# Input projection on 32-column weight slices in place of reordered Wx tiles, FFN contractions issued as two 64-row halves, and a retuned prologue

A Trainium2 kernel in Tile, reviewed for correctness before it was run.

## The reference

~~~python
import numpy as np
import jax
import jax.numpy as jnp
def _softmax(x, axis=-1):
    return jax.nn.softmax(x, axis=axis)
def _gelu(x):
    return jax.nn.gelu(x, approximate=True)
def _silu(x):
    return jax.nn.silu(x)
def _sigmoid(x):
    return jax.nn.sigmoid(x)
def _layernorm(x, axis=-1, eps=1e-05):
    m = jnp.mean(x, axis=axis, keepdims=True)
    v = jnp.var(x, axis=axis, keepdims=True)
    return (x - m) / jnp.sqrt(v + eps)
def _scatter_add(tgt, idx, src, axis=0):
    return tgt.at[idx].add(src)
def _segment_sum(src, seg, n):
    return jax.ops.segment_sum(src, seg, n)
kernel_name = 'mk_adaln_ffn_d1_seqx_r4_59272d'
def setup_inputs(seed: int=0):
    np.random.seed(seed)
    _w = jnp.asarray
    def _rec_inputs():
        import jax
        import jax.numpy as jnp
        _rk = jax.random.key(seed)
        x = -0.000125 + 0.9999 * jax.random.normal(jax.random.fold_in(_rk, 1), (32, 64, 256), jnp.float32)
        _lenS = 64 - jax.random.randint(jax.random.fold_in(_rk, 7), (32,), 0, max(1, 64 // 4) + 1, jnp.int32)
        _lenS2 = 64 - jax.random.randint(jax.random.fold_in(_rk, 8), (32,), 0, max(1, 64 // 4) + 1, jnp.int32)
        cond_1024 = -0.00493535 + 1.00056 * jax.random.normal(jax.random.fold_in(_rk, 11), (32, 256), jnp.float32)
        return (x, cond_1024)
    x, cond_1024 = _rec_inputs()
    def _L0_cond_setup():
        import jax, jax.numpy as jnp
        import numpy as np
        import math
        N, T, D, H = (64, 128, 256, 256)
        def lstm_forward(x, h0, Wx, Wh, b):
            Hd = h0.shape[1]
            xW = jnp.einsum('ntd,dg->ntg', x, Wx) + b
            c0 = jnp.zeros_like(h0)
            def step(carry, xw_t):
                prev_h, prev_c = carry
                a = xw_t + prev_h @ Wh
                i = jax.nn.sigmoid(a[:, :Hd])
                f = jax.nn.sigmoid(a[:, Hd:2 * Hd])
                o = jax.nn.sigmoid(a[:, 2 * Hd:3 * Hd])
                g = jnp.tanh(a[:, 3 * Hd:])
                next_c = f * prev_c + i * g
                next_h = o * jnp.tanh(next_c)
                return ((next_h, next_c), next_h)
            (_, _), hs = jax.lax.scan(step, (h0, c0), jnp.swapaxes(xW, 0, 1))
            return jnp.swapaxes(hs, 0, 1)
        key = jax.random.key(seed)
        k1, k2, k3, k4 = jax.random.split(key, 4)
        x = jax.random.normal(k1, (N, T, D), dtype=jnp.float32)
        h0 = jax.random.normal(k2, (N, H), dtype=jnp.float32)
        Wx = jax.random.normal(k3, (D, 4 * H), dtype=jnp.float32) / math.sqrt(D)
        Wh = jax.random.normal(k4, (H, 4 * H), dtype=jnp.float32) / math.sqrt(H)
        b = jnp.zeros((4 * H,), dtype=jnp.float32)
        return {'x': x, 'h0': h0, 'Wx': Wx, 'Wh': Wh, 'b': b}
    _L0_cond_all = _L0_cond_setup()
    _L0_cond_in = {k: v for k, v in _L0_cond_all.items() if k in ('Wx', 'Wh', 'b')}
    del _L0_cond_all
    def _L0_ffn_setup():
        import jax, jax.numpy as jnp
        import numpy as np
        import math
        D_IN = 256
        FEATURES = (1024, 1024, 256)
        BATCH, SEQ = (8, 512)
        def _conn_dense(kernel_bool, x):
            w = jnp.where(kernel_bool, jnp.float32(1.0), jnp.float32(-1.0))
            return x @ w
        key = jax.random.key(seed)
        kx, kk0, kk1, kk2 = jax.random.split(key, 4)
        x = jax.random.normal(kx, (BATCH, SEQ, D_IN), dtype=jnp.float32)
        k0 = jax.random.randint(kk0, (2 * D_IN, FEATURES[0]), 0, 2).astype(jnp.bool_)
        k1 = jax.random.randint(kk1, (FEATURES[0], FEATURES[1]), 0, 2).astype(jnp.bool_)
        k2 = jax.random.randint(kk2, (FEATURES[1], FEATURES[2]), 0, 2).astype(jnp.bool_)
        s0 = jnp.asarray(1.0 / math.sqrt(2 * D_IN), dtype=jnp.float32)
        s1 = jnp.asarray(1.0 / math.sqrt(FEATURES[0]), dtype=jnp.float32)
        s2 = jnp.asarray(1.0 / math.sqrt(FEATURES[1]), dtype=jnp.float32)
        return {'x': x, 'k0': k0, 'k1': k1, 'k2': k2, 's0': s0, 's1': s1, 's2': s2}
    _L0_ffn_all = _L0_ffn_setup()
    _L0_ffn_in = {k: v for k, v in _L0_ffn_all.items() if k in ('k0', 'k1', 'k2', 's0', 's1', 's2')}
    del _L0_ffn_all
    return {'x': x, 'cond_1024': cond_1024, 'L0_cond_Wx': _L0_cond_in['Wx'], 'L0_cond_Wh': _L0_cond_in['Wh'], 'L0_cond_b': _L0_cond_in['b'], 'L0_ffn_k0': _L0_ffn_in['k0'], 'L0_ffn_k1': _L0_ffn_in['k1'], 'L0_ffn_k2': _L0_ffn_in['k2'], 'L0_ffn_s0': _L0_ffn_in['s0'], 'L0_ffn_s1': _L0_ffn_in['s1'], 'L0_ffn_s2': _L0_ffn_in['s2']}
def reference(x, cond_1024, L0_cond_Wx, L0_cond_Wh, L0_cond_b, L0_ffn_k0, L0_ffn_k1, L0_ffn_k2, L0_ffn_s0, L0_ffn_s1, L0_ffn_s2):
    import jax
    import jax.numpy as jnp
    def _L0_cond_ref(x, h0, Wx, Wh, b):
        import jax, jax.numpy as jnp
        import numpy as np
        import math
        N, T, D, H = (64, 128, 256, 256)
        def lstm_forward(x, h0, Wx, Wh, b):
            Hd = h0.shape[1]
            xW = jnp.einsum('ntd,dg->ntg', x, Wx) + b
            c0 = jnp.zeros_like(h0)
            def step(carry, xw_t):
                prev_h, prev_c = carry
                a = xw_t + prev_h @ Wh
                i = jax.nn.sigmoid(a[:, :Hd])
                f = jax.nn.sigmoid(a[:, Hd:2 * Hd])
                o = jax.nn.sigmoid(a[:, 2 * Hd:3 * Hd])
                g = jnp.tanh(a[:, 3 * Hd:])
                next_c = f * prev_c + i * g
                next_h = o * jnp.tanh(next_c)
                return ((next_h, next_c), next_h)
            (_, _), hs = jax.lax.scan(step, (h0, c0), jnp.swapaxes(xW, 0, 1))
            return jnp.swapaxes(hs, 0, 1)
        return lstm_forward(x, h0, Wx, Wh, b)
    def _L0_ffn_ref(x, k0, k1, k2, s0, s1, s2):
        import jax, jax.numpy as jnp
        import numpy as np
        import math
        D_IN = 256
        FEATURES = (1024, 1024, 256)
        BATCH, SEQ = (8, 512)
        def _conn_dense(kernel_bool, x):
            w = jnp.where(kernel_bool, jnp.float32(1.0), jnp.float32(-1.0))
            return x @ w
        h = jnp.concatenate([x, -x], axis=-1)
        h = s0 * _conn_dense(k0, h)
        h = jax.nn.relu(h) * 2
        h = s1 * _conn_dense(k1, h)
        h = jax.nn.relu(h) * 2
        h = s2 * _conn_dense(k2, h)
        return h
    x = x + _L0_ffn_ref(_L0_cond_ref(x, cond_1024, L0_cond_Wx, L0_cond_Wh, L0_cond_b), L0_ffn_k0, L0_ffn_k1, L0_ffn_k2, L0_ffn_s0, L0_ffn_s1, L0_ffn_s2)
    return x
_drawn_inputs = setup_inputs
def setup_inputs(seed=0):
    import zlib
    import numpy as np
    out = dict(_drawn_inputs(seed))
    spreads = {'L0_cond_b': (0.0, 0.1)}
    factors = {}
    for name, (base, spread) in spreads.items():
        noise = np.random.default_rng([zlib.crc32(name.encode()), seed]).standard_normal(out[name].shape)
        drawn = base * np.exp(spread * noise) if base else spread * noise
        out[name] = jnp.asarray(drawn.astype(out[name].dtype))
    for name, factor in factors.items():
        out[name] = (out[name] * factor).astype(out[name].dtype)
    return out
~~~

## The kernel before

This version passed the check below.

~~~python
from collections import deque
from contextlib import ExitStack
import concourse.bass as bass
import concourse.tile as tile
from concourse import mybir
from concourse.bass import ts
from concourse._compat import with_exitstack
F32 = mybir.dt.float32
F32R = mybir.dt.float32r
U8 = mybir.dt.uint8
AF = mybir.ActivationFunctionType
ALU = mybir.AluOpType
PSUM = bass.MemoryType.PSUM
@with_exitstack
def lstm_ffn(ctx: ExitStack, tc: tile.TileContext, x, cond, wx_d, wh_d, b_d, k0_d, k1_d, k2_d, s0_d, s1_d, s2_d, out):
    nc = tc.nc
    P = 128
    N, T, D = x.shape
    H = cond.shape[1]
    G = 4 * H
    NQ = 4
    HQ = H // NQ
    F0 = k0_d.shape[1]
    F1 = k1_d.shape[1]
    FC0, FC1 = F0 // P, F1 // P
    NM = G // P
    SB = 16
    NB = T // SB
    TB = SB * N
    SH = 4
    PER_STEP = 12
    LAG = SB + 1
    WARM_UP = 8
    const = ctx.enter_context(tc.tile_pool(name="const", bufs=1))
    xpool = ctx.enter_context(tc.tile_pool(name="x", bufs=4))
    gpool = ctx.enter_context(tc.tile_pool(name="xg", bufs=NB))
    apool = ctx.enter_context(tc.tile_pool(name="act", bufs=24))
    hpool = ctx.enter_context(tc.tile_pool(name="hist", bufs=2))
    cell = ctx.enter_context(tc.tile_pool(name="cell", bufs=2))
    upool = ctx.enter_context(tc.tile_pool(name="bits", bufs=4))
    ps_g = ctx.enter_context(tc.tile_pool(name="ps_g", bufs=2, space=PSUM))
    ps_f = ctx.enter_context(tc.tile_pool(name="ps_f", bufs=4, space=PSUM))
    ps_o = ctx.enter_context(tc.tile_pool(name="ps_o", bufs=2, space=PSUM))
    ctx.enter_context(tc.manual_schedule())
    def act(shape, dtype, name):
        return apool.tile(shape, dtype, tag="act", name=name)
    xq = {}
    def load_x(i, half, engines):
        t = xq[i, half] = xpool.tile([P, SB // 2, HQ], F32, tag="x", name=f"x{i}_{half}")
        t0 = i * SB + half * (SB // 2)
        for q in range(NQ):
            engines[q % len(engines)].dma_start(
                out=t[q * N : (q + 1) * N], in_=x[:, t0 : t0 + SB // 2, ts(q, HQ)]
            )
    small = const.tile([P, 96], F32, name="small")
    b_raw, bias = small[:, :32], small[:, 32:64]
    nc.vector.memset(b_raw, 0.0)
    wh = const.tile([P, 2, G], F32, name="wh")
    w0 = const.tile([P, 2, F0], F32R, name="w0")
    w1 = const.tile([P, FC0, F1], F32R, name="w1")
    w2 = const.tile([P, 2, FC1, P], F32R, name="w2")
    warm = const.tile([P, 40], F32, name="warm")
    nc.vector.memset(warm, 0.0)
    idle = const.tile([P, 512], mybir.dt.bfloat16, name="idle")
    nc.vector.memset(idle, 0.0)
    wx_rows = wx_d.rearrange("(q b j) g -> q j b g", q=NQ, b=2)
    wx_first = [act([P, 2, H], F32, f"wx_{g}") for g in range(2)]
    wx_rest = gpool.tile([P, 2, 2 * H], F32, tag="xg", name="wx_rest")
    wxf = wx_first + [wx_rest[:, :, ts(g, H)] for g in range(2)]
    def rows(t, q):
        return t[q * 32 : (q + 1) * 32]
    load_x(0, 0, [nc.sync, nc.scalar])
    for q in range(NQ):
        engine = (nc.sync, nc.scalar)[q % 2]
        engine.dma_start(out=rows(wx_first[0], q), in_=wx_rows[q, :, :, :H])
    load_x(0, 1, [nc.sync, nc.scalar])
    nc.scalar.activation(warm[:, 1:2], warm[:, :1], AF.Sigmoid)
    b_rows = b_d.rearrange("(g q b j) -> q g b j", g=4, q=NQ, b=2)
    for q in range(NQ):
        nc.gpsimd.dma_start(out=b_raw[q * 32 : q * 32 + NM], in_=b_rows[q])
    for q in range(NQ):
        nc.sync.dma_start(out=rows(wx_first[1], q), in_=wx_rows[q, :, :, ts(1, H)])
    for q in range(NQ):
        nc.sync.dma_start(out=rows(wx_rest, q), in_=wx_rows[q, :, :, 2 * H :])
    wh_rows = wh_d.rearrange("(q b j) g -> q j b g", q=NQ, b=2)
    for q in range(NQ):
        nc.sync.dma_start(out=rows(wh, q), in_=wh_rows[q])
    h_first = const.tile([P, HQ], F32, name="h_first")
    nc.gpsimd.dma_start(out=h_first, in_=cond.rearrange("n (q j) -> q n j", q=NQ))
    scales = []
    for i, s_d in enumerate((s0_d, s1_d, s2_d)):
        s = const.tile([P, 1], F32, name=f"s{i}")
        nc.gpsimd.dma_start(out=s, in_=s_d.partition_broadcast(P))
        scales.append(s)
    load_x(1, 0, [nc.sync])
    load_x(1, 1, [nc.sync])
    k0_rows = k0_d.rearrange("(s q b j) g -> s q j b g", s=2, q=NQ, b=2)
    k0_bits = []
    for i in range(2):
        t = act([P, 2, F0], U8, f"k0_{i}")
        for q in range(NQ):
            nc.sync.dma_start(out=rows(t, q), in_=k0_rows[i, q])
        k0_bits.append(t)
    sgn2, nsgn2, nsgn = [], [], []
    for i, s in enumerate(scales[:2]):
        g2 = const.tile([P, 1], F32, name=f"sgn2_{i}")
        nc.gpsimd.tensor_scalar(g2, s, 0.0, 4.0, ALU.is_ge, ALU.mult)
        nc.gpsimd.tensor_scalar(g2, g2, -2.0, 0.0, ALU.add, ALU.add)
        gn2 = const.tile([P, 1], F32, name=f"nsgn2_{i}")
        nc.gpsimd.tensor_scalar(gn2, g2, -1.0, 0.0, ALU.mult, ALU.add)
        gn = const.tile([P, 1], F32, name=f"nsgn_{i}")
        nc.gpsimd.tensor_scalar(gn, g2, -0.5, 0.0, ALU.mult, ALU.add)
        sgn2.append(g2)
        nsgn2.append(gn2)
        nsgn.append(gn)
    total = const.tile([P, 1], F32, name="total")
    nc.gpsimd.tensor_tensor(total, scales[0], sgn2[0], ALU.mult)
    nc.gpsimd.tensor_tensor(total, total, scales[1], ALU.mult)
    nc.gpsimd.tensor_tensor(total, total, sgn2[1], ALU.mult)
    nc.gpsimd.tensor_tensor(total, total, scales[2], ALU.mult)
    minus1 = const.tile([P, 1], F32, name="minus1")
    nc.gpsimd.memset(minus1, -1.0)
    k1_rows = k1_d.rearrange("(k p) f -> k p f", p=P)
    k2_rows = k2_d.rearrange("(k p) f -> p k f", p=P)
    bits = {}
    def load_bits(i):
        if i >= FC0 + 2:
            return
        t = bits[i] = upool.tile([P, 1024], U8, tag="bits", name=f"bits{i}")
        if i < FC0:
            nc.sync.dma_start(out=t, in_=k1_rows[i])
        else:
            nc.sync.dma_start(out=t.rearrange("p (k f) -> p k f", k=4), in_=k2_rows[:, ts(i - FC0, 4), :])
    def make_w0(k, half):
        cols = ts(half, F0 // 2)
        tmp = act([P, F0 // 2], F32, f"w0t{k}{half}")
        nc.scalar.activation(tmp, k0_bits[0][:, k, cols], AF.Identity, scale=sgn2[0])
        nc.vector.scalar_tensor_tensor(
            w0[:, k, cols], k0_bits[1][:, k, cols], nsgn2[0], tmp, ALU.mult, ALU.add
        )
    def make_w1(k):
        nc.scalar.activation(w1[:, k, :], bits[k], AF.Identity, bias=nsgn[1], scale=sgn2[1])
        load_bits(4 + k)
    def make_w2(k, m):
        nc.scalar.activation(
            w2[:, m, ts(k, 4)].rearrange("p k (q j) -> p k q j", q=NQ),
            bits[FC0 + k].rearrange("p (k q m j) -> p m k q j", k=4, q=NQ, m=2)[:, m],
            AF.Identity,
            bias=minus1,
            scale=2.0,
        )
    xT = {}
    def turn_x(i, half):
        full = act([P, SB // 2, 2, N], F32, f"xT{i}_{half}")
        nc.vector.transpose(
            full.rearrange("p t b n -> p (t b n)"), xq[i, half].rearrange("p t j -> p (t j)")
        )
        xT[i, half] = full
    wx = []
    def order_wx(g, copy):
        t = act([P, 2, 2, P], F32, f"wxo{g}")
        for k in range(2):
            copy(
                t[:, k].rearrange("p b (q j) -> p b q j", q=NQ),
                wxf[g][:, k, :].rearrange("p (q b j) -> p b q j", q=NQ, b=2),
            )
        wx.append(t)
    xg = {}
    def x_block(i):
        xg[i] = gpool.tile([P, SB, G // NQ], F32, tag="xg", name=f"xg{i}")
        side = 2 if i == 0 else 1
        for m0 in range(0, NM, side):
            ps = [ps_f.tile([P, 2, SB // 2, N], F32, tag="pf", name=f"px{i}_{m0 + j}") for j in range(side)]
            for half in range(2):
                for j in range(side):
                    g, b = divmod(m0 + j, 2)
                    for k in range(2):
                        nc.tensor.matmul(
                            ps[j][:, half],
                            wx[g][:, k, b, :],
                            xT[i, half][:, :, k, :],
                            start=(k == 0),
                            stop=(k == 1),
                            skip_group_check=True,
                        )
                        if k == 0:
                            yield 2
                    if half:
                        finish_x(i, m0 + j, ps[j])
                    yield 2
    def finish_x(i, m, p):
        out_t = xg[i]
        tmp = act([P, TB], F32, f"xb{i}_{m}")
        def turn(out_t=out_t, m=m, tmp=tmp):
            nc.vector.transpose(out_t[:, :, ts(m, 32)], tmp.rearrange("p (t n) -> p t n", n=N))
        def add_bias(m=m, p=p, tmp=tmp, turn=turn):
            nc.scalar.activation(
                tmp, p.rearrange("p h t n -> p (h t n)"), AF.Identity, bias=bias[:, m : m + 1]
            )
            on_vector(turn)
        on_scalar(add_bias)
    vector_queue, scalar_queue = deque(), deque()
    late = [False]
    def on_vector(f):
        vector_queue.append(f)
    def on_scalar(f):
        if late[0]:
            scalar_queue.append(f)
        else:
            f()
    def flush_vector(n=None):
        while vector_queue and n != 0:
            vector_queue.popleft()()
            n = None if n is None else n - 1
    wh_q = wh.rearrange("p k (g q j) -> p k q g j", g=4, q=NQ)
    hist, hparts = {}, {}
    def gates_from_h(t, hT):
        g = ps_g.tile([P, 4, HQ], F32, tag="gates", name=f"gates{t}")
        for k in range(2):
            for q in range(NQ):
                nc.tensor.matmul(
                    g[q * N : (q + 1) * N],
                    hT[:, k, :],
                    wh_q[:, k, q],
                    start=(k == 0),
                    stop=(k == 1),
                    skip_group_check=True,
                )
        return g
    def cell_step(t, g, c):
        a = cell.tile([P, 4, HQ], F32, tag="a", name=f"a{t}")
        nc.vector.tensor_tensor(
            a.rearrange("p g j -> p (g j)"), g.rearrange("p g j -> p (g j)"), xg[t // SB][:, t % SB, :], ALU.add
        )
        flush_vector()
        sig = cell.tile([P, 3, HQ], F32, tag="sig", name=f"sig{t}")
        nc.scalar.activation(sig, a[:, 0:3, :], AF.Sigmoid)
        cand = cell.tile([P, HQ], F32, tag="cand", name=f"cand{t}")
        nc.scalar.activation(cand, a[:, 3, :], AF.Tanh)
        while scalar_queue:
            scalar_queue.popleft()()
        kept = cell.tile([P, HQ], F32, tag="kept", name=f"kept{t}")
        nc.vector.tensor_mul(kept, sig[:, 1, :], c)
        new = cell.tile([P, HQ], F32, tag="new", name=f"new{t}")
        nc.vector.tensor_mul(new, sig[:, 0, :], cand)
        c = cell.tile([P, HQ], F32, tag="c", name=f"c{t}")
        nc.vector.tensor_add(c, kept, new)
        th = cell.tile([P, HQ], F32, tag="th", name=f"th{t}")
        nc.scalar.activation(th, c, AF.Tanh)
        h = cell.tile([P, HQ], F32, tag="h", name=f"h{t}")
        nc.vector.tensor_mul(h, sig[:, 2, :], th)
        i, s = divmod(t, SH)
        if s == 0:
            hist[i] = hpool.tile([P, 2, SH * N], F32, tag="hist", name=f"hist{i}")
        hT = hist[i][:, :, ts(s, N)]
        nc.vector.transpose(hT, h.rearrange("p (b j) -> p b j", b=2))
        return c, hT
    def split_h(i):
        b, s = divmod(i, SB // SH)
        if s == 0:
            hparts[b] = (
                hpool.tile([P, 2, TB], F32R, tag="hhi", name=f"hhi{b}"),
                hpool.tile([P, 2, TB], F32R, tag="hlo", name=f"hlo{b}"),
            )
        hi, lo = (p[:, :, ts(s, SH * N)] for p in hparts[b])
        full = hist.pop(i)
        nc.scalar.copy(hi, full)
        nc.vector.tensor_tensor(lo, full, hi, ALU.subtract)
    def evict(p, name):
        hi, lo = act([P, TB], F32R, f"{name}h"), act([P, TB], F32R, f"{name}l")
        nc.scalar.activation(hi, p, AF.Relu)
        on_vector(lambda: nc.vector.scalar_tensor_tensor(lo, p, 0.0, hi, ALU.max, ALU.subtract))
        return hi, lo
    def output(b, po):
        for half in range(2):
            o = act([P, SB // 2, 2, 32], F32, f"o{b}_{half}")
            for m in range(2):
                nc.vector.transpose(
                    o[:, :, m, :], po[m][:, ts(half, TB // 2)].rearrange("p (t n) -> p t n", n=N)
                )
                yield
            o = o.rearrange("p t m j -> p t (m j)")
            nc.vector.scalar_tensor_tensor(o, o, total, xq[b, half], ALU.mult, ALU.add)
            store(b, half, o, [nc.sync])
            yield
    def store(b, half, o, engines):
        t0 = b * SB + half * (SB // 2)
        for q in range(NQ):
            engines[q % len(engines)].dma_start(
                out=out[:, t0 : t0 + SB // 2, ts(q, HQ)], in_=o[q * N : (q + 1) * N]
            )
    def last_output(b, po, m, os):
        for half in range(2):
            if m == 0:
                os.append(act([P, SB // 2, 2, 32], F32, f"o{b}_{half}"))
            nc.vector.transpose(
                os[half][:, :, m, :], po[m][:, ts(half, TB // 2)].rearrange("p (t n) -> p t n", n=N)
            )
            o, res = os[half][:, :, m, :], xq[b, half][:, :, ts(m, 32)]
            if m == 0:
                nc.scalar.activation(o, o, AF.Identity, scale=total)
                nc.gpsimd.tensor_tensor(o, o, res, ALU.add)
            else:
                nc.vector.scalar_tensor_tensor(o, o, total, res, ALU.mult, ALU.add)
                store(b, half, os[half].rearrange("p t m j -> p t (m j)"), [nc.sync, nc.scalar])
    def ffn_block(b):
        hi, lo = hparts.pop(b)
        a0 = []
        for m in range(FC0):
            p = ps_f.tile([P, TB], F32, tag="pf", name=f"p0_{b}_{m}")
            for n, (k, a) in enumerate(((0, hi), (0, lo), (1, hi), (1, lo))):
                nc.tensor.matmul(p, w0[:, k, ts(m, P)], a[:, k, :], start=(n == 0), stop=(n == 3))
                if n < 3:
                    yield 1
            a0.append(evict(p, f"a0_{b}_{m}"))
            yield 1
        flush_vector()
        for half in range(2):
            load_x(b, half, [nc.sync])
        po = [ps_o.tile([P, TB], F32, tag="po", name=f"po{b}_{m}") for m in range(2)]
        a1, os = {}, []
        def layer2(pairs):
            for m, k in pairs:
                for n in range(2):
                    nc.tensor.matmul(
                        po[m], w2[:, m, k], a1[k][n], start=(k == 0 and n == 0), stop=(k == FC1 - 1 and n == 1)
                    )
                    yield 1
                if k == FC1 - 1 and b == NB - 1:
                    last_output(b, po, m, os)
        p1 = {}
        order = [(m, k) for ks in (range(0, 6), range(6, FC0)) for m in (0, 1) for k in ks]
        order += [(m, k) for m in range(2, FC1) for k in range(FC0)]
        for m, k in order:
            if k == 0:
                p1[m] = ps_f.tile([P, TB], F32, tag="pf", name=f"p1_{b}_{m}")
            for n in range(2):
                nc.tensor.matmul(
                    p1[m],
                    w1[:, k, ts(m, P)],
                    a0[k][n],
                    start=(k == 0 and n == 0),
                    stop=(k == FC0 - 1 and n == 1),
                )
                if not (k == FC0 - 1 and n == 1):
                    yield 1
            if k == FC0 - 1:
                flush_vector()
                a1[m] = evict(p1.pop(m), f"a1_{b}_{m}")
                yield 1
                if m >= 2 and m < FC1 - 1:
                    yield from layer2([(0, m - 2), (1, m - 2)])
        last = FC1 - 1
        yield from layer2([(0, last - 2), (0, last - 1), (1, last - 2)])
        flush_vector()
        yield from layer2([(0, last), (1, last - 1), (1, last)])
        if b < NB - 1:
            outputs.append(output(b, po))
    outputs = deque()
    p_idle = ps_f.tile([P, TB], F32, tag="pf", name="p_idle")
    for n in range(WARM_UP):
        nc.tensor.matmul(p_idle, idle[:, :P], idle, start=True, stop=True)
    turn_x(0, 0)
    order_wx(0, nc.vector.tensor_copy)
    turn_x(0, 1)
    nc.vector.transpose(bias, b_raw)
    order_wx(1, nc.scalar.copy)
    for i in range(4):
        load_bits(i)
    hT = const.tile([P, 2, N], F32, name="hT_first")
    c = cell.tile([P, HQ], F32, tag="c", name="c_first")
    nc.vector.memset(c, 0.0)
    then = {
        1: lambda: order_wx(2, nc.scalar.copy),
        3: lambda: order_wx(3, nc.scalar.copy),
        5: lambda: turn_x(1, 0),
        6: lambda: nc.vector.transpose(hT, h_first.rearrange("p (b j) -> p b j", b=2)),
        7: lambda: turn_x(1, 1),
    }
    n = 0
    for _ in x_block(0):
        if vector_queue:
            flush_vector()
            n += 1
            if n in then:
                then[n]()
    def fill():
        for i in range(1, NB):
            yield from x_block(i)
        for b in range(NB):
            yield from ffn_block(b)
    chores = deque()
    chores += [lambda k=k, h=h: make_w0(k, h) for k in range(2) for h in range(2)]
    chores += [lambda k=k: make_w1(k) for k in range(FC0)]
    chores += [lambda k=k, m=m: make_w2(k, m) for k in range(2) for m in range(2)]
    turns = {1: (2, 0), 3: (2, 1), 7: (3, 0), 9: (3, 1)}
    for i in (2, 3):
        for half in range(2):
            load_x(i, half, [nc.sync])
    work = fill()
    first = (NB - 1) * NM * 8
    done = 0
    for t in range(T):
        g = gates_from_h(t, hT)
        c, hT = cell_step(t, g, c)
        flush_vector()
        due = None
        if t in turns:
            turn_x(*turns[t])
        if chores and t % SH != SH - 1 and not LAG <= t < LAG + 3:
            due = chores.popleft()
        if outputs and next(outputs[0], "end") == "end":
            outputs.popleft()
        goal = (t + 1) * first // LAG if t < LAG else first + (t + 1 - LAG) * PER_STEP
        while done < goal:
            before = len(vector_queue)
            done += next(work)
            if due and len(vector_queue) > before:
                due()
                due, late[0] = None, True
            if len(vector_queue) > 1:
                flush_vector(1)
        late[0] = False
        if due:
            due()
        if t % SH == SH - 1:
            split_h(t // SH)
    for n, _ in enumerate(work):
        flush_vector()
        if outputs and n % 4 == 0 and next(outputs[0], "end") == "end":
            outputs.popleft()
_INS = [
    "x", "cond_1024", "L0_cond_Wx", "L0_cond_Wh", "L0_cond_b",
    "L0_ffn_k0", "L0_ffn_k1", "L0_ffn_k2", "L0_ffn_s0", "L0_ffn_s1", "L0_ffn_s2",
]
def kernel(**inputs):
    import numpy as _np
    import concourse.bacc as _bacc
    import concourse.tile as _tile
    from concourse import mybir as _mybir
    from concourse.bass_utils import run_bass_kernel_spmd as _run
    nc = _bacc.Bacc("TRN2", target_bir_lowering=False, num_devices=1)
    arrays, args = {}, []
    for name in _INS:
        a = _np.ascontiguousarray(inputs[name])
        arrays[f"in_{name}_dram"] = a
        args.append(nc.dram_tensor(f"in_{name}_dram", a.shape, _mybir.dt.from_np(a.dtype), kind="ExternalInput").ap())
    x = inputs["x"]
    args.append(nc.dram_tensor("out_dram", x.shape, _mybir.dt.float32, kind="ExternalOutput").ap())
    with _tile.TileContext(nc) as tc:
        lstm_ffn(tc, *args)
    r = _run(nc, [arrays], core_ids=[0])
    return r.results[0]["out_dram"]
~~~

## The change

The version removes the copies that reordered Wx. Each weight tile is used as it lands from DMA, and four 32-column matmuls place their results in the four partition quadrants of the PSUM tile. The FFN products go through a helper that cuts each 128-row contraction into two 64-row matmuls accumulating into the same output, so that the array can work as row tiles. Warm-up length, PSUM pairing in the first block and the points of the remaining prologue chores are adjusted to the shorter start.

~~~diff
--- before.py
+++ after.py
@@ -29,9 +29,9 @@
     TB = SB * N
     SH = 4
     PER_STEP = 12
     LAG = SB + 1
-    WARM_UP = 8
+    WARM_UP = 9
     const = ctx.enter_context(tc.tile_pool(name="const", bufs=1))
     xpool = ctx.enter_context(tc.tile_pool(name="x", bufs=4))
     gpool = ctx.enter_context(tc.tile_pool(name="xg", bufs=NB))
     apool = ctx.enter_context(tc.tile_pool(name="act", bufs=24))
@@ -63,26 +63,23 @@
     nc.vector.memset(warm, 0.0)
     idle = const.tile([P, 512], mybir.dt.bfloat16, name="idle")
     nc.vector.memset(idle, 0.0)
     wx_rows = wx_d.rearrange("(q b j) g -> q j b g", q=NQ, b=2)
-    wx_first = [act([P, 2, H], F32, f"wx_{g}") for g in range(2)]
-    wx_rest = gpool.tile([P, 2, 2 * H], F32, tag="xg", name="wx_rest")
-    wxf = wx_first + [wx_rest[:, :, ts(g, H)] for g in range(2)]
+    wx = [act([P, 2, H], F32, f"wx{g}") for g in range(4)]
     def rows(t, q):
         return t[q * 32 : (q + 1) * 32]
     load_x(0, 0, [nc.sync, nc.scalar])
     for q in range(NQ):
         engine = (nc.sync, nc.scalar)[q % 2]
-        engine.dma_start(out=rows(wx_first[0], q), in_=wx_rows[q, :, :, :H])
+        engine.dma_start(out=rows(wx[0], q), in_=wx_rows[q, :, :, :H])
     load_x(0, 1, [nc.sync, nc.scalar])
     nc.scalar.activation(warm[:, 1:2], warm[:, :1], AF.Sigmoid)
     b_rows = b_d.rearrange("(g q b j) -> q g b j", g=4, q=NQ, b=2)
     for q in range(NQ):
         nc.gpsimd.dma_start(out=b_raw[q * 32 : q * 32 + NM], in_=b_rows[q])
-    for q in range(NQ):
-        nc.sync.dma_start(out=rows(wx_first[1], q), in_=wx_rows[q, :, :, ts(1, H)])
-    for q in range(NQ):
-        nc.sync.dma_start(out=rows(wx_rest, q), in_=wx_rows[q, :, :, 2 * H :])
+    for g in range(1, 4):
+        for q in range(NQ):
+            nc.sync.dma_start(out=rows(wx[g], q), in_=wx_rows[q, :, :, ts(g, H)])
     wh_rows = wh_d.rearrange("(q b j) g -> q j b g", q=NQ, b=2)
     for q in range(NQ):
         nc.sync.dma_start(out=rows(wh, q), in_=wh_rows[q])
     h_first = const.tile([P, HQ], F32, name="h_first")
@@ -155,35 +152,26 @@
         nc.vector.transpose(
             full.rearrange("p t b n -> p (t b n)"), xq[i, half].rearrange("p t j -> p (t j)")
         )
         xT[i, half] = full
-    wx = []
-    def order_wx(g, copy):
-        t = act([P, 2, 2, P], F32, f"wxo{g}")
-        for k in range(2):
-            copy(
-                t[:, k].rearrange("p b (q j) -> p b q j", q=NQ),
-                wxf[g][:, k, :].rearrange("p (q b j) -> p b q j", q=NQ, b=2),
-            )
-        wx.append(t)
     xg = {}
     def x_block(i):
         xg[i] = gpool.tile([P, SB, G // NQ], F32, tag="xg", name=f"xg{i}")
-        side = 2 if i == 0 else 1
-        for m0 in range(0, NM, side):
+        for m0, side in ((0, 2), *((m, 1) for m in range(2, NM))) if i == 0 else ((m, 1) for m in range(NM)):
             ps = [ps_f.tile([P, 2, SB // 2, N], F32, tag="pf", name=f"px{i}_{m0 + j}") for j in range(side)]
             for half in range(2):
                 for j in range(side):
                     g, b = divmod(m0 + j, 2)
                     for k in range(2):
-                        nc.tensor.matmul(
-                            ps[j][:, half],
-                            wx[g][:, k, b, :],
-                            xT[i, half][:, :, k, :],
-                            start=(k == 0),
-                            stop=(k == 1),
-                            skip_group_check=True,
-                        )
+                        for q in range(NQ):
+                            nc.tensor.matmul(
+                                ps[j][q * 32 : (q + 1) * 32, half],
+                                wx[g][:, k, ts(2 * q + b, 32)],
+                                xT[i, half][:, :, k, :],
+                                start=(k == 0),
+                                stop=(k == 1),
+                                skip_group_check=True,
+                            )
                         if k == 0:
                             yield 2
                     if half:
                         finish_x(i, m0 + j, ps[j])
@@ -302,15 +290,18 @@
                 nc.gpsimd.tensor_tensor(o, o, res, ALU.add)
             else:
                 nc.vector.scalar_tensor_tensor(o, o, total, res, ALU.mult, ALU.add)
                 store(b, half, os[half].rearrange("p t m j -> p t (m j)"), [nc.sync, nc.scalar])
+    def quads(p, w, a, start, stop):
+        for k in range(2):
+            nc.tensor.matmul(p, w[k * 64 : (k + 1) * 64], a[k * 64 : (k + 1) * 64], start=start and k == 0, stop=stop, skip_group_check=True)
     def ffn_block(b):
         hi, lo = hparts.pop(b)
         a0 = []
         for m in range(FC0):
             p = ps_f.tile([P, TB], F32, tag="pf", name=f"p0_{b}_{m}")
             for n, (k, a) in enumerate(((0, hi), (0, lo), (1, hi), (1, lo))):
-                nc.tensor.matmul(p, w0[:, k, ts(m, P)], a[:, k, :], start=(n == 0), stop=(n == 3))
+                quads(p, w0[:, k, ts(m, P)], a[:, k, :], n == 0, n == 3)
                 if n < 3:
                     yield 1
             a0.append(evict(p, f"a0_{b}_{m}"))
             yield 1
@@ -321,11 +312,9 @@
         a1, os = {}, []
         def layer2(pairs):
             for m, k in pairs:
                 for n in range(2):
-                    nc.tensor.matmul(
-                        po[m], w2[:, m, k], a1[k][n], start=(k == 0 and n == 0), stop=(k == FC1 - 1 and n == 1)
-                    )
+                    quads(po[m], w2[:, m, k], a1[k][n], k == 0 and n == 0, k == FC1 - 1 and n == 1)
                     yield 1
                 if k == FC1 - 1 and b == NB - 1:
                     last_output(b, po, m, os)
         p1 = {}
@@ -334,15 +323,9 @@
         for m, k in order:
             if k == 0:
                 p1[m] = ps_f.tile([P, TB], F32, tag="pf", name=f"p1_{b}_{m}")
             for n in range(2):
-                nc.tensor.matmul(
-                    p1[m],
-                    w1[:, k, ts(m, P)],
-                    a0[k][n],
-                    start=(k == 0 and n == 0),
-                    stop=(k == FC0 - 1 and n == 1),
-                )
+                quads(p1[m], w1[:, k, ts(m, P)], a0[k][n], k == 0 and n == 0, k == FC0 - 1 and n == 1)
                 if not (k == FC0 - 1 and n == 1):
                     yield 1
             if k == FC0 - 1:
                 flush_vector()
@@ -360,23 +343,19 @@
     p_idle = ps_f.tile([P, TB], F32, tag="pf", name="p_idle")
     for n in range(WARM_UP):
         nc.tensor.matmul(p_idle, idle[:, :P], idle, start=True, stop=True)
     turn_x(0, 0)
-    order_wx(0, nc.vector.tensor_copy)
     turn_x(0, 1)
     nc.vector.transpose(bias, b_raw)
-    order_wx(1, nc.scalar.copy)
     for i in range(4):
         load_bits(i)
     hT = const.tile([P, 2, N], F32, name="hT_first")
     c = cell.tile([P, HQ], F32, tag="c", name="c_first")
     nc.vector.memset(c, 0.0)
     then = {
-        1: lambda: order_wx(2, nc.scalar.copy),
-        3: lambda: order_wx(3, nc.scalar.copy),
-        5: lambda: turn_x(1, 0),
-        6: lambda: nc.vector.transpose(hT, h_first.rearrange("p (b j) -> p b j", b=2)),
-        7: lambda: turn_x(1, 1),
+        4: lambda: turn_x(1, 0),
+        5: lambda: nc.vector.transpose(hT, h_first.rearrange("p (b j) -> p b j", b=2)),
+        6: lambda: turn_x(1, 1),
     }
     n = 0
     for _ in x_block(0):
         if vector_queue:
~~~

## The check

The check is the build for the chip, then a run in the instruction-level simulator with its race detector on. The run must end, and the outputs must be finite and agree with the reference within bounds. The ways it can end:

A. it passes
B. a data race: two accesses to the same memory (SBUF, PSUM or DRAM) that nothing orders, a PSUM bank conflict among them
C. a semaphore race: a wait that different increments can meet, or an increment or clear that is not ordered with a wait and can change what the wait sees
D. deadlock or hang: instructions wait on each other for ever, whether the build finds the cycle, the simulator stops, or the run times out
E. NaN or inf turns up in an output or on the way
F. wrong values: finite, but they differ from the reference by more than the check allows
G. a read of memory that was never written or still holds another tile's data, or an access out of bounds
H. the build refuses the kernel: no space, an operand or instruction that the hardware rules do not allow, or a check of the builder such as low-precision accumulation
I. the chip stops the program with an error

## The review, before the run

**Row halves in `quads` (highest risk).** Each FFN product is now two matmuls, on `w[k * 64 : (k + 1) * 64]` and `a[k * 64 : (k + 1) * 64]`, both into the same `p`.
- Operands starting at partitions 0 and 64 put the two on different row tiles of the array.
- `p` is `[P, TB]` F32, 512 floats, one whole bank, and M=128 covers all four quadrants. Both halves therefore write the same bank and the same quadrants.
- They are issued back to back with no yield, semaphore or other engine between them. The next `quads` call on the same bank again alternates row tiles.
- The count per block is 32 calls in layer 0, 128 in layer 1 and 32 in layer 2. Over four blocks that makes 768 pairs, each 512 columns wide.

The Trainium skill's page "PSUM — Partial Sum Buffer" says that different row tiles may not access one bank at the same time and that software must keep them apart. It reports a collision error from four fp32 columns per matmul upwards.

The skill's page "TensorE: Matmul & The Clock Gate" describes row tiles as starting about 4 ns apart, and gives each row tile its own bank when packing. In-order completion does not remove the overlap.

The old full-height matmul had one row tile and no such pair. Tile sees two TensorE instructions, so a wait between them is not to be expected. No line in the code closes this hazard. What remains open is whether the check models row-tile concurrency or treats TensorE writes as ordered.

**Written-bits in `quads`.** `start=start and k == 0` clears once, and the second half accumulates. `stop=stop` is set on both halves of the last call, so a matmul follows a stop. `skip_group_check=True` covers that, and eviction comes after both halves. If the halves run in order, the sum matches the old one up to fp32 rounding.

**Operand rules.** The halves are float32r with K=64 and M=128 at bases 0 and 64, which are legal row positions. Float32r with a partial row group is new in this kernel, so a small chance of refusal stays.

**Column slices in `x_block`.** The old copy took column `q*64 + b*32 + j` to `(b, q*32 + j)`. `ts(2 * q + b, 32)` selects the same columns, and the output `ps[j][q * 32 : (q + 1) * 32, half]` puts them on the same partitions. These are F32, K=128, M=32 matmuls, the shape `gates_from_h` already uses. They are column tiles in different quadrants of one bank, which is allowed. `start=(k == 0)` clears per quadrant. When half 1 clears the bank's bits, half 0 is complete and its data stays.

**Wx loads.** Sixteen DMAs fill `rows(wx[g], q)` with `[32, 2, 256]` each, covering all 128 partitions. The row order (q, b, j) matches `turn_x`. Nothing is read unwritten.

**Slots.**
- `act` tiles are all 2 KB with 24 slots. Four `wx` tiles now live until `x_block(3)`, as the four `wxo` tiles did, and the two extra `wx_first` tiles are gone, so pressure falls.
- `xg` drops from five tiles to four in four slots.
- `ps_f` has four slots. The first block holds at most one pair and then single tiles.

**Prologue counts.** In block 0, `finish_x` queues a turn eight times: twice for the pair, then for m=2 to 7. `n` reaches 8, so keys 4, 5 and 6 all fire. `hT` is written at 5, before step 0. `xT[1, 0]` and `xT[1, 1]` are written before `x_block(1)`.

**Work counts.** Each m still yields 8, so `first = (NB - 1) * NM * 8` holds. `quads` sits inside the old yields, so `PER_STEP` pacing is unchanged.

**Race on evict and output.** ScalarE and VectorE read `p` and `po` as before. Tile orders them after the last half, which completes last.

The place that deserves the least trust is the pair of matmuls in `quads` sharing one bank from two row tiles.

A 0.37, B 0.48, C 0.01, D 0.02, E 0.01, F 0.02, G 0.01, H 0.06, I 0.02

Forecast: B

## The result

The version failed with a data race.

~~~text
PsumBankConflict: PSUM bank conflict (core 0): PE WRITE(p0_0_0_1404) and the earlier PE WRITE(p0_0_0_1404) both use PSUM bank 5, partitions 0-31, and nothing orders them: the earlier instruction is PE instruction #675 and engine PE is only synchronized with PE instructions through #642. PSUM collision: two Tensor Engine matmuls from different row tiles (stationary operands at SBUF partitions 0 and 64, tiling mode 64x128) write the same PSUM bank quadrant (partitions 0-127 and 0-127) without ordering. The PE array runs different row tiles of one tiling mode concurrently; on trn2 this is NRT error 1004 (PSUM_COLLISION) at 4 or more fp32 columns per matmul and silently wrong sums at 1-2 columns. Order the two with a semaphore wait, or put them on different banks. (neuron-cc's scheduler fences such pairs, in a pass concourse does not run; Tile serializes the accesses to each PSUM bank.)
Prior Instruction I-1405 :  PE Matmult out=[dt.float32@p0_0_0_1404_set:[[512, 128], [1, 512]]] in=[dt.float32r@hhi0_628_set:[[1024, 64], [1, 512]], dt.float32r@w0_90_set:[[2048, 64], [1, 128]]] start_tensor_calc=True stop_tensor_calc=False tile_size=(64, 128) tile_position=(0, 0) 
Current Instruction I-1406 :  PE Matmult out=[dt.float32@p0_0_0_1404_set:[[512, 128], [1, 512]]] in=[dt.float32r@hhi0_628_set+65536:[[1024, 64], [1, 512]], dt.float32r@w0_90_set+131072:[[2048, 64], [1, 128]]] start_tensor_calc=False stop_tensor_calc=False tile_size=(64, 128) tile_position=(64, 0) 
~~~

## Why

**Fault.** The body of `quads` causes it:

`nc.tensor.matmul(p, w[k * 64 : (k + 1) * 64], a[k * 64 : (k + 1) * 64], start=start and k == 0, stop=stop, skip_group_check=True)`

For k = 0 the operands start at partition 0, for k = 1 at partition 64. These are two row tiles of the array. Both matmuls write the same `p`, a `[P, TB]` F32 tile. `TB` is 16 * 32 = 512 floats, so `p` is one full bank over all 128 partitions.

**How the message comes about.**
- The tile named in the message is `p0_0_0`, so this is `ffn_block(0)` with m = 0.
- I-1405 reads `hhi0` and `w0` with no offset at `tile_position=(0, 0)`, with `start_tensor_calc=True`. That is the first half of the first call, `quads(p, w0[:, k, ts(m, P)], a[:, k, :], n == 0, n == 3)` with n = 0.
- I-1406 reads `hhi0_628_set+65536` and `w0_90_set+131072`. A row of `hhi0` is 1024 elements and a row of `w0` is 2048, so both offsets are 64 rows. It sits at `tile_position=(64, 0)`, the second half of the same call.
- Nothing stands between the two. PE had synchronised with its own instructions only through #642, while the earlier half is #675. The detector treats row tiles as concurrent, so program order on PE does not order the writes.

`x_block` yields 64 per block, 192 for blocks 1 to 3, and `first` is 3 * 8 * 8 = 192. It is used up at t = 16, so the first `quads` call falls in step t = 17, after every `x_block` matmul in code order.

**More than one pair.** In layer 0 each tile gets four calls, that is eight matmuls alternating between the two row tiles in one bank. That gives seven adjacent pairs of different row tiles. A wait only between the halves of a call would leave the change from the second half to the next call's first half open. Layers 1 and 2 use the same helper.

**Repair (not run).** Replace the loop in `quads` with one full-height matmul:

`nc.tensor.matmul(p, w, a, start=start, stop=stop)`

This is the product that the passing version issued at the same three places. It has one row tile, so it removes the concurrency and does not merely silence the check. Giving each half its own bank is no small repair. The pools already take 2 + 4 + 2 = 8 banks, and `evict` and the output steps would have to add two PSUM tiles.

**Unrelated.** `skip_group_check=True` and the start and stop flags do not order the writes, and changing them would not cure the conflict. `WARM_UP`, the `wx` loads and the keys of `then` play no part. The 32-column slices in `x_block` write different quadrants and are not the pair reported.

**Not settled.** The message says that Tile serializes the accesses to each PSUM bank, yet these two had no order. Whether `tc.manual_schedule()` is the reason is not shown. The run stopped here, so neither the output values nor the rest of the change is confirmed.

## On a chip

It would do harm on a chip. The Trainium skill's page "PSUM — Partial Sum Buffer" reports, as measured on trn2, that two TensorE writes from different row tiles of one tiling mode into one bank and quadrant raise error 1004 at four or more fp32 columns per matmul, and these write 512. The tool message says the same; this kernel itself was not run on a chip.

## The review in hindsight

The review was right and named the exact pair. The deciding step was to look at the start partitions of the operands: "Operands starting at partitions 0 and 64 put the two on different row tiles of the array." It then combined this with the observation that both halves fill the same bank and quadrants, and that in-order completion does not remove the overlap.

It also saw that the next call alternates row tiles again, so the hazard is not confined to one pair.

It left open "whether the check models row-tile concurrency" and gave A a chance of 0.37 on that ground. The run answers that: the detector does model it. Nothing in the kernel could have settled the point beforehand, so this is no flaw. Its judgement that a wait between the halves was "not to be expected" was borne out; the reason it gave, that Tile sees two TensorE instructions, is not shown.

## What to carry to other kernels

When a contraction is cut into row slices of one tiling mode that start at different partitions, each slice is a different row tile, and the array may run them at once. Check that two such matmuls never write the same PSUM bank and quadrant without a wait or an explicit drain between them; program order on TensorE is not enough, even within one accumulation group. Slices of the stationary operand's columns at one row position are a different case: different column tiles may write disjoint partitions of one bank at the same time. Check also the step from one accumulating call to the next, since it can switch row tiles too.
